# A change to a kernel

A Trainium2 kernel in raw Bass. Each change is traced through the code before it is run; then its result is given, and at the end why.

## The inputs

From the reference program:

~~~python
kernel_name = 'mk_audio_tower_d4_tok_audfeat256_r4_b3e719'
~~~

The reference program's inputs, by name, type and shape:

~~~text
x: float32 [16, 250, 64]
L0_tok_W_qry: float32 [64, 64]
L0_tok_W_key: float32 [64, 64]
L0_tok_v: float32 [64]
L0_tok_b: float32 [64]
L0_attn_Wq: float32 [64, 64]
L0_attn_bq: float32 [64]
L0_attn_Wk: float32 [64, 64]
L0_attn_bk: float32 [64]
L0_attn_Wv: float32 [64, 64]
L0_attn_bv: float32 [64]
L0_ffn_attention_mask: float32 [8, 1, 1, 1024]
L0_ffn_wr: float32 [64, 1]
L0_ffn_br: float32 [1]
L0_ffn_w1: float32 [64, 256]
L0_ffn_b1: float32 [256]
L0_ffn_w2: float32 [256, 64]
L0_ffn_b2: float32 [64]
L1_attn_Wqkv: float32 [192, 64]
L1_attn_bqkv: float32 [192]
L1_attn_Wproj: float32 [64, 64]
L1_attn_bproj: float32 [64]
L1_attn_temperature: float32 [1, 8, 1, 1]
L1_ffn_Wr: float32 [64, 64]
L1_ffn_br: float32 [64]
L1_ffn_W1: float32 [64, 64, 128]
L1_ffn_b1: float32 [64, 128]
L1_ffn_W2: float32 [64, 128, 64]
L1_ffn_b2: float32 [64, 64]
L2_attn_W_Q: float32 [64, 64]
L2_attn_W_K: float32 [64, 64]
L2_attn_W_V: float32 [64, 64]
L2_ffn_Wr: float32 [64, 8]
L2_ffn_br: float32 [8]
L2_ffn_W1: float32 [8, 64, 64]
L2_ffn_b1: float32 [8, 64]
L2_ffn_g1: float32 [8, 64]
L2_ffn_be1: float32 [8, 64]
L2_ffn_m1: float32 [8, 64]
L2_ffn_v1: float32 [8, 64]
L2_ffn_W2: float32 [8, 64, 64]
L2_ffn_b2: float32 [8, 64]
L2_ffn_g2: float32 [8, 64]
L2_ffn_be2: float32 [8, 64]
L2_ffn_m2: float32 [8, 64]
L2_ffn_v2: float32 [8, 64]
L2_ffn_Wo: float32 [8, 64, 64]
L2_ffn_bo: float32 [8, 64]
L3_attn_ln_gamma: float32 [64]
L3_attn_ln_beta: float32 [64]
L3_attn_Wq: float32 [64, 64]
L3_attn_bq: float32 [64]
L3_attn_Wk: float32 [64, 64]
L3_attn_bk: float32 [64]
L3_attn_Wv: float32 [64, 64]
L3_attn_bv: float32 [64]
L3_attn_Wpos: float32 [64, 64]
L3_attn_bpos: float32 [64]
L3_attn_Wo: float32 [64, 64]
L3_attn_bo: float32 [64]
L3_attn_u_bias: float32 [1, 4, 1, 16]
L3_attn_v_bias: float32 [1, 4, 1, 16]
L3_ffn_W1: float32 [64, 256]
L3_ffn_b1: float32 [256]
L3_ffn_Wg: float32 [256, 8]
L3_ffn_bg: float32 [8]
L3_ffn_Wd: float32 [8, 256, 64]
L3_ffn_bd: float32 [8, 64]
~~~

## The kernel

This version passes the check below. Parts that the changes do not touch are left out, as marked.

~~~python
from contextlib import ExitStack
import numpy as np
import concourse.bass as bass
from concourse import mybir
F32 = mybir.dt.float32
I32 = mybir.dt.int32
U32 = mybir.dt.uint32
BF16 = mybir.dt.bfloat16
ALU = mybir.AluOpType
ACT = mybir.ActivationFunctionType
AX = mybir.AxisListType
SEQS, FRAMES, FEAT, WINDOW = 16, 250, 64, 9
POS = FRAMES - WINDOW + 1
PAIRS = SEQS // 2
COLS = PAIRS * POS
TILE = POS // 2
TILES = 2 * PAIRS
CHUNK = 4 * TILE
CHUNKS = COLS // CHUNK
# ... lines 20 to 22 left out
def chunk(c):
    return slice(c * CHUNK, (c + 1) * CHUNK)
def tile(j):
    return slice(j * TILE, (j + 1) * TILE)
class Stage:
# ... lines 28 to 38 left out
    def sb(self, name, shape, dt=F32):
        return self.ctx.enter_context(self.nc.sbuf_tensor(f"{self.name}_{name}", shape, dt))
    def sem(self, name):
        self.sems.append(self.nc.alloc_semaphore(f"{self.name}_{name}"))
        return self.sems[-1]
# ... lines 44 to 52 left out
        for name, (group, r, at, k) in where.items():
# ... lines 54 to 65 left out
def layer_norm(nc, name, h, x, w, ps, group=None):
# ... lines 67 to 122 left out
def window_attention(nc, x_dram, h, w, ps):
    with Stage(nc, "win") as s:
# ... lines 125 to 131 left out
        total = s.sb("total", [TILE, TILES * 2])
# ... lines 133 to 136 left out
        sum_ready, hidden_ready, scores_ready, scores_kept = s.sem("sum_ready"), s.sem("hidden_ready"), s.sem("scores_ready"), s.sem("scores_kept")
        turned, top_ready, less_top, exp_ready = s.sem("turned"), s.sem("top_ready"), s.sem("less_top"), s.sem("exp_ready")
# ... lines 139 to 142 left out
        with nc.Block() as block:
# ... lines 144 to 170 left out
                    mm = pe.transpose(ps[4][0:TILE, 18 * j:18 * j + 18], scores[:, tile(j)], w["ident"][0:18, 0:18])
# ... lines 172 to 174 left out
                    mm = pe.transpose(ps[j // 4][0:18, tile(j % 4)], token[:, 2 * j:2 * j + 2, :], w["ident"][0:TILE, 0:TILE])
# ... lines 176 to 187 left out
            def _(act):
# ... lines 189 to 198 left out
                for c in range(CHUNKS):
                    act.wait_ge(scores_ready, c + 1)
                    act.activation(scores[:, chunk(c)], ps[c][32 * c:32 * c + 18, :CHUNK], ACT.Copy).then_inc(scores_kept, 1)
# ... lines 202 to 204 left out
                for c in range(CHUNKS):
                    act.wait_ge(rows_turned, c + 1)
                    act.activation(weight_rows[0:18, chunk(c)], ps[c][0:18, :CHUNK], ACT.Copy).then_inc(rows_kept, 1)
            @block.vector
            def _(dve):
# ... lines 210 to 214 left out
                for o in range(WINDOW):
                    dve.tensor_tensor(hidden[:, o], query[:], key[:, :, o:o + POS], ALU.add).then_inc(sum_ready, 1)
                dve.wait_ge(turned, 1)
                got = ps[4][0:TILE, 0:18 * TILES].rearrange("p (a o) -> p a o", o=WINDOW)
                dve.tensor_reduce(top[:], got, AX.X, ALU.max).then_inc(top_ready, 1)
                dve.wait_ge(top_ready, 1)
                dve.tensor_tensor(token[:], got, top[:].unsqueeze(2).to_broadcast([TILE, 2 * TILES, WINDOW]), ALU.subtract).then_inc(less_top, 1)
                dve.wait_ge(exp_ready, 1)
                dve.tensor_reduce(total[:], token[:], AX.X, ALU.add).then_inc(total_ready, 1)
                dve.wait_ge(total_ready, 1)
                dve.reciprocal(top[:], total[:]).then_inc(inverse_ready, 1)
# ... lines 226 to 252 left out
def batch_axis_attention(nc, h, x, w, ps):
    blocks, hd = 8, 8
    with Stage(nc, "mix") as s:
# ... lines 256 to 260 left out
        total = s.sb("total", [TILE, 2 * blocks])
        inverse = s.sb("inverse", [TILE, 2 * blocks])
# ... lines 263 to 266 left out
        qkv_ready, qkv_kept = s.sem("qkv_ready"), s.sem("qkv_kept")
        q_top, q_less, q_exp, q_total, q_inverse, q_scaled = (
            s.sem(n) for n in ("q_top", "q_less", "q_exp", "q_total", "q_inverse", "q_scaled"))
        key_entry_ready, key_entry_kept, value_entry_ready, value_entry_kept = (
            s.sem(n) for n in ("key_entry_ready", "key_entry_kept", "value_entry_ready", "value_entry_kept"))
        key_top_ready, key_exp, key_inverse_ready, key_scaled = (
            s.sem(n) for n in ("key_top_ready", "key_exp", "key_inverse_ready", "key_scaled"))
        value_row_ready, value_row_kept, key_row_ready, key_row_kept = (
            s.sem(n) for n in ("value_row_ready", "value_row_kept", "key_row_ready", "key_row_kept"))
        q_entry_ready, q_entry_kept, context_ready, context_kept = (
            s.sem(n) for n in ("q_entry_ready", "q_entry_kept", "context_ready", "context_kept"))
        mixed_ready, mixed_kept, back_ready, h_ready = (s.sem(n) for n in ("mixed_ready", "mixed_kept", "back_ready", "h_ready"))
# ... lines 279 to 281 left out
        with nc.Block() as block:
            @block.tensor
            def _(pe):
# ... lines 285 to 288 left out
                def turn(name, first, ready):
                    for b in range(4):
                        for k in range(4):
                            src = pos_major[name][:, b // 2, 4 * (b % 2) + k].rearrange("p r j -> p (r j)")
                            mm = pe.transpose(ps[first + b][:, tile(k)], src, w["ident"][0:TILE, 0:TILE])
                        mm.then_inc(ready, 1)
# ... lines 295 to 297 left out
                            mm = pe.transpose(ps[first + b][0:TILE, 128 * k:128 * k + 128], entry_major[name][:, tile(4 * b + k)], w["ident"])
# ... lines 299 to 328 left out
                for j in range(TILES):
                    src = mixed[:, j % 2, 2 * (j // 2):2 * (j // 2) + 2].rearrange("p r h j -> p (r h j)")
                    mm = pe.transpose(ps[j // 4][:, tile(j % 4)], src, w["ident"][0:TILE, 0:TILE])
                    if j % 4 == 3:
                        mm.then_inc(back_ready, 1)
            @block.scalar
            def _(act):
                for b in range(4):
                    act.wait_ge(key_entry_ready, b + 1)
                    act.activation(entries("key", b), ps[b][:, :CHUNK].rearrange("p (k c) -> p k c", k=4), ACT.Copy).then_inc(key_entry_kept, 1)
# ... lines 339 to 345 left out
                for b in range(4):
                    act.wait_ge(key_row_ready, b + 1)
                    act.activation(row_major["key"][:, 4 * b:4 * b + 4, :], ps[b][0:TILE, :].rearrange("p (k e) -> p k e", k=4), ACT.Copy).then_inc(key_row_kept, 1)
                for b in range(4):
                    act.wait_ge(q_entry_ready, b + 1)
                    act.activation(entries("query", b), ps[4 + b][:, :CHUNK].rearrange("p (k c) -> p k c", k=4), ACT.Copy).then_inc(q_entry_kept, 1)
                for n in range(2):
                    act.wait_ge(context_ready, n + 1)
                    act.activation(context[:, 4 * n:4 * n + 4, :], ps[n][:].rearrange("p (a n) -> p a n", a=4), ACT.Copy).then_inc(context_kept, 1)
            @block.vector
            def _(dve):
                for j in range(TILES):
                    dve.wait_ge(qkv_ready, j + 1)
                    for i, n in enumerate(("query", "key", "value")):
                        got = ps[j % 8][0:TILE, 128 * i:128 * i + 128].rearrange("p (a h j) -> p h a j", a=2, h=blocks)
                        bias = w["mix_qkvb"][0:TILE, 64 * i:64 * i + 64].rearrange("p (h j) -> p h j", h=blocks).unsqueeze(2).to_broadcast([TILE, blocks, 2, hd])
                        dve.tensor_tensor(pos_major[n][:, j % 2, :, 2 * (j // 2):2 * (j // 2) + 2], got, bias, ALU.add).then_inc(qkv_kept, 1)
# ... lines 363 to 369 left out
                for b in range(4):
                    dve.wait_ge(value_entry_ready, b + 1)
                    dve.tensor_copy(entries("value", b), ps[4 + b][:, :CHUNK].rearrange("p (k c) -> p k c", k=4)).then_inc(value_entry_kept, 1)
                dve.wait_ge(q_exp, 1)
                dve.tensor_reduce(total[:], wide, AX.X, ALU.add).then_inc(q_total, 1)
                dve.wait_ge(q_total, 1)
                dve.reciprocal(inverse[:], total[:]).then_inc(q_inverse, 1)
                dve.wait_ge(q_inverse, 1)
                dve.tensor_scalar(top[:], inverse[:], float(SEQS * hd) ** 0.5, None, ALU.mult).then_inc(q_inverse, 1)
                dve.wait_ge(key_exp, blocks)
                dve.reciprocal(key_inverse[:], key_total[:]).then_inc(key_inverse_ready, 1)
# ... lines 381 to 386 left out
                for b in range(4):
                    dve.wait_ge(value_row_ready, b + 1)
                    dve.tensor_copy(row_major["value"][:, 4 * b:4 * b + 4, :], ps[4 + b][0:TILE, :].rearrange("p (k e) -> p k e", k=4)).then_inc(value_row_kept, 1)
                for t in range(2):
                    for n in range(2):
                        dve.wait_ge(mixed_ready, 2 * t + n + 1)
                        dst = mixed[:, t, :, 4 * n:4 * n + 4].rearrange("p r h j -> p h r j")
                        dve.tensor_copy(dst, ps[4 + 2 * t + n][0:TILE, :].rearrange("p (h r j) -> p h r j", h=4, r=SEQS)).then_inc(mixed_kept, 1)
                for c in range(CHUNKS):
                    dve.wait_ge(back_ready, c + 1)
                    dve.tensor_tensor(h[:, chunk(c)], h[:, chunk(c)], ps[c][:, :CHUNK], ALU.add).then_inc(h_ready, 1)
                dve.wait_ge(h_ready, CHUNKS)
def top_half_ffn(nc, h, x, w, ps):
    kept_tokens = max(1, int(0.5 * POS)) - 1
    with Stage(nc, "cap") as s:
# ... lines 402 to 410 left out
        score_ready, score_kept, score_spread = s.sem("score_ready"), s.sem("score_kept"), s.sem("score_spread")
        counted, rank_ready, gate_ready = s.sem("counted"), s.sem("rank_ready"), s.sem("gate_ready")
        gate_spread, gate_kept = s.sem("gate_spread"), s.sem("gate_kept")
        up_ready, up_kept, down_ready = s.sem("up_ready"), s.sem("up_kept"), s.sem("down_ready")
        gated, h_plus_x, h_ready = s.sem("gated"), s.sem("h_plus_x"), s.sem("h_ready")
        with nc.Block() as block:
            @block.tensor
            def _(pe):
# ... lines 419 to 422 left out
                for b in range(8):
                    for k in range(4):
                        j = 4 * (b % 4) + k
                        mm = pe.transpose(ps[b][0:TILE, tile(k)], score[:, j, b // 4].unsqueeze(1).to_broadcast([TILE, TILE]), w["ident"][0:TILE, 0:TILE])
# ... lines 427 to 435 left out
                for c in range(CHUNKS):
                    for k in range(4):
                        mm = pe.transpose(ps[c][:, tile(k)], gate_wide[:, 4 * c + k].rearrange("p a f -> p (a f)"), w["ident"][0:TILE, 0:TILE])
# ... lines 439 to 447 left out
            def _(act):
# ... lines 449 to 452 left out
                for c in range(CHUNKS):
                    act.wait_ge(gate_spread, c + 1)
                    act.activation(gate_f[:, chunk(c)], ps[c][:, :CHUNK], ACT.Copy).then_inc(gate_kept, 1)
            @block.vector
            def _(dve):
# ... lines 458 to 483 left out
                for c in range(CHUNKS):
                    dve.wait_ge(gated, c + 1)
                    dve.tensor_tensor(h[:, chunk(c)], h[:, chunk(c)], out[:, chunk(c)], ALU.add).then_inc(h_ready, 1)
                dve.wait_ge(h_ready, CHUNKS)
            @block.gpsimd
            def _(pool):
                pool.tensor_tensor(h[:], h[:], x[:], ALU.add).then_inc(h_plus_x, 1)
def taylor_attention(nc, h, x, w, ps):
    heads, hd, feats, group = 8, 8, 45, 8
    eps = 1e-12
    scale = float(hd) ** 0.25
    seqs = 2 * TILES
    with Stage(nc, "tay") as s:
# ... lines 497 to 518 stand in the diff
            flat = phi.rearrange("p a h f -> p (a h) f")
            at = 0
            for i in range(hd):
                k = hd - i
                last = eng.tensor_tensor(flat[:, :, at:at + k], flat[:, :, 36 + i:37 + i].to_broadcast([TILE, n * heads, k]),
                                         flat[:, :, 36 + i:44], ALU.mult)
                at += k
                last.then_inc(done, 1)
        with nc.Block() as block:
            @block.tensor
            def _(pe):
                for j in range(TILES):
# ... lines 531 to 585 stand in the diff
                act.activation(squares, qkv[:, 0:2].rearrange("p i j a f -> p i (j a) f"), ACT.Square).then_inc(squared, 1)
                act.wait_ge(norm2_ready, 1)
                act.activation(norm[:, 0], norm2[:, 0], ACT.Sqrt, scale=scale * scale).then_inc(norm_ready, 1)
# ... lines 589 to 602 stand in the diff
                    dve.wait_ge(qkv_ready, j + 1)
                    dve.tensor_tensor(qkv[:, :, j].rearrange("p i a f -> p i (a f)"), ps[j % 8][0:TILE, 0:384].rearrange("p (i f) -> p i f", i=3),
                                      w["tay_qkvb"][0:TILE, :].rearrange("p (i f) -> p i f", i=3), ALU.add).then_inc(qkv_kept, 1)
                dve.wait_ge(squared, 1)
                dve.tensor_reduce(norm2[:].rearrange("p i a h -> p (i a h)"), squares.rearrange("p i a (h e) -> p (i a h) e", e=hd), AX.X, ALU.add).then_inc(norm2_ready, 1)
                dve.wait_ge(norm_ready, 2)
                dve.tensor_scalar(norm[:], norm[:], eps, None, ALU.max).then_inc(norm_safe, 1)
                dve.wait_ge(norm_safe, 1)
                dve.reciprocal(norm2[:], norm[:]).then_inc(norm_inverse, 1)
                dve.wait_ge(norm_inverse, 1)
                dve.tensor_scalar(factor[:, 1], norm2[:, 1], scale, None, ALU.mult).then_inc(factor_ready, 1)
                dve.scalar_tensor_tensor(factor[:, 0], norm2[:, 0], scale * scale, w["tay_temp"][0:TILE, :].unsqueeze(1).to_broadcast([TILE, seqs, heads]),
                                         ALU.mult, ALU.mult).then_inc(factor_ready, 1)
                dve.wait_ge(factor_ready, 2)
# ... lines 617 to 647 stand in the diff
                    lo = group * n
                    pool.tensor_tensor(phi_q[:, n % 2, :, :, 36:44], vectors(0, lo, group),
                                       factor[:, 0, lo:lo + group].unsqueeze(3).to_broadcast([TILE, group, heads, hd]), ALU.mult).then_inc(query_unit, 1)
                    pool.wait_ge(query_unit, n + 1)
                    products(pool, phi_q[:, n % 2], group, query_products)
def expert_routing(nc, x, w, ps, r):
    cols = 2 * TILES
    tokens = r["tokens"]
    with Stage(nc, "route") as s:
        token_major = s.sb("token_major", [TILE, cols, FEAT])
        logits = s.sb("logits", [TILE, cols, EXPERTS])
        best = s.sb("best", [TILE, cols, 8])
        best_at = s.sb("best_at", [TILE, cols, 8], U32)
# ... lines 661 to 666 left out
        before = s.sb("before", [TILE, EXPERTS, cols], BF16)
        keep = s.sb("keep", [TILE, EXPERTS, cols], BF16)
        earlier = s.sb("earlier", [TILE, TILE], BF16)
# ... lines 670 to 681 left out
        split = s.sb("split", [TILE, 2, cols * 2])
# ... lines 683 to 687 left out
        (logits_ready, logits_kept, token_ready, token_kept, best_ready, index_ready, chosen_ready, gap_ready, ratio_ready,
         gates_ready, hot_ready, picked_ready, consts_ready, running_ready, before_ready, counts_ready, count_steps, prefix_ready,
         places_ready, product_ready, slot_ready, split_ready, hot_tiles, source_ready, low_kept, expert_turned, expert_kept,
         combine_ready, combine_turned, combine_kept, stored) = (s.sem(n) for n in (
# ... lines 692 to 694 left out
             "combine_ready combine_turned combine_kept stored").split())
        with nc.Block() as block:
            @block.tensor
            def _(pe):
# ... lines 699 to 702 left out
                for j in range(TILES):
                    mm = pe.transpose(ps[4 + j // 4][0:TILE, 128 * (j % 4):128 * (j % 4) + 128], x[:, tile(j)], w["ident"])
# ... lines 705 to 715 left out
                pe.transpose(ps[4][0:1, 128:256], expert_col[:], w["ident"]).then_inc(expert_turned, 1)
# ... lines 717 to 726 left out
                    mm = pe.transpose(ps[j // 4][:, tile(j % 4)], combine[:, 2 * j:2 * j + 2].rearrange("p a e -> p (a e)"), w["ident"][0:TILE, 0:TILE])
# ... lines 728 to 730 left out
            def _(act):
                act.activation(earlier[:], w["moe_tri"][0:TILE, :], ACT.Copy).then_inc(consts_ready, 1)
                act.activation(ones[:], w["moe_ones"][0:TILE, :], ACT.Copy).then_inc(consts_ready, 1)
                for b in range(4):
                    act.wait_ge(token_ready, b + 1)
                    act.activation(token_major[:, 8 * b:8 * b + 8].rearrange("p a f -> p (a f)"), ps[4 + b][0:TILE, :], ACT.Copy).then_inc(token_kept, 1)
# ... lines 737 to 739 left out
                act.activation(r["expert"][:], ps[4][0:1, 128:256], ACT.Copy).then_inc(expert_kept, 1)
                act.wait_ge(source_ready, 4)
                act.activation(low_digit[:], ps[6][:, 0:128], ACT.Copy).then_inc(low_kept, 1)
                for c in range(CHUNKS):
                    act.wait_ge(combine_turned, c + 1)
                    act.activation(r["combine_t"][:, chunk(c)], ps[c][:, :CHUNK], ACT.Copy).then_inc(combine_kept, 1)
            @block.vector
            def _(dve):
# ... lines 748 to 767 left out
                dve.reciprocal(r["gates"][:, 0], denominator[:]).then_inc(gates_ready, 1)
# ... lines 769 to 810 left out
                dve.tensor_copy(split[:], split_i[:]).then_inc(split_ready, 1)
                dve.wait_ge(split_ready, 3)
                iota = w["iota"][0:TILE, :].unsqueeze(1).to_broadcast([TILE, cols, 128])
                for half in range(2):
# ... lines 815 to 817 left out
                    dve.tensor_tensor(lane_hot, iota, split[:, 0, mine].unsqueeze(2).to_broadcast([TILE, cols, 128]), ALU.is_equal).then_inc(hot_tiles, 1)
                    dve.tensor_tensor(tile_hot, iota, split[:, 1, mine].unsqueeze(2).to_broadcast([TILE, cols, 128]), ALU.is_equal).then_inc(hot_tiles, 1)
# ... lines 820 to 842 left out
def expert_tables(nc, w, ps, r, experts_in):
    ring, group = 8, 4
    rounds = TABLE_TILES // ring
    with Stage(nc, "table") as s:
# ... lines 847 to 852 left out
        rows_here = s.sem("rows_here")
        rows_turned, rows_kept, hidden_ready, hidden_kept, hidden_turned, hidden_t_kept, out_ready, out_kept, ones_ready = (
            s.sem(n) for n in "rows_turned rows_kept hidden_ready hidden_kept hidden_turned hidden_t_kept out_ready out_kept ones_ready".split())
        stored = [s.sem(f"stored{g}") for g in range(2)]
        w1, w2 = r["w1"], r["w2"]
        table = r["table"].rearrange("(t l) f -> l t f", l=128)
        with nc.Block() as block:
# ... lines 860 to 867 left out
            def _(pe):
# ... lines 869 to 894 left out
                def second_product(i, step):
                    registers, expert = experts_of(i, step)
                    for g in range(2):
# ... lines 898 to 901 left out
                        mm.then_inc(out_ready, 1)
# ... lines 903 to 910 left out
                pe.wait_ge(ones_ready, 1)
# ... lines 912 to 920 left out
            def _(dve):
                dve.memset(rows_t[FEAT:FEAT + 1], 1.0).then_inc(ones_ready, 1)
# ... lines 923 to 936 left out
            def _(act):
# ... lines 938 to 941 left out
                def keep_out(i):
                    for g in range(2):
                        act.wait_ge(out_ready, i * 2 + (g + 1))
# ... lines 945 to 962 left out
def expert_sum(nc, h, w, ps, r):
    cols = 2 * TILES
    with Stage(nc, "sum") as s:
        rows_in = s.sb("rows_in", [TILE, cols, 2, FEAT])
        total = s.sb("total", [TILE, cols, FEAT])
        gathered = [s.pool_dma_sem(f"gathered{c}") for c in range(CHUNKS)]
        scaled, total_ready, out_ready, h_ready = s.sem("scaled"), s.sem("total_ready"), s.sem("out_ready"), s.sem("h_ready")
# ... lines 970 to 997 left out
                        mm = pe.matmul(ps[c][:, tile(k)], total[:, 2 * j:2 * j + 2].rearrange("p a f -> p (a f)"), w["ident"][0:TILE, 0:TILE],
                                       start=False, stop=(k == 3), skip_group_check=True)
# ... lines 1000 to 1019 left out
def retention(nc, h, x, w, ps):
    wide = POS + TILE
    with Stage(nc, "ret") as s:
        query = s.sb("query", [128, COLS])
        key = s.sb("key", [128, COLS])
        turned = s.sb("turned", [128, 2, COLS])
        value = s.sb("value", [TILE, TILES, 128])
        kept = s.sb("kept", [TILE, 4, wide])
        (q_ready, q_scaled, rotated, value_ready, value_kept, score_ready, score_kept, out_ready, h_ready) = (
            s.sem(n) for n in "q_ready q_scaled rotated value_ready value_kept score_ready score_kept out_ready h_ready".split())
        with nc.Block() as block:
            @block.tensor
            def _(pe):
# ... lines 1033 to 1045 left out
                def scores(q):
# ... lines 1047 to 1050 left out
                    at = POS * p
                    pe.matmul(ps[4 + q % 4][0:TILE, 0:POS], key[half, tile(2 * p)], query[half, at:at + POS], start=True, stop=True)
                    pe.matmul(ps[4 + q % 4][0:TILE, POS:wide], key[half, tile(2 * p + 1)], query[half, at + TILE:at + POS], start=True, stop=True).then_inc(score_ready, 1)
                def outputs(q):
                    p, a = q // 2, q % 2
                    pe.wait_ge(score_kept, q + 1)
                    dst = ps[p // 2][64 * a:64 * a + 64, POS * (p % 2):POS * (p % 2) + POS]
                    pe.matmul(dst, value[:, 2 * p, 64 * a:64 * a + 64], kept[:, q % 4, 0:POS], start=True, stop=False)
                    pe.matmul(dst[:, TILE:], value[:, 2 * p + 1, 64 * a:64 * a + 64], kept[:, q % 4, POS:wide], start=False, stop=True).then_inc(out_ready, 1)
# ... lines 1060 to 1096 left out
def soft_mixture(nc, h, x, w, ps):
    experts = 8
    with Stage(nc, "mixture") as s:
# ... lines 1100 to 1103 left out
        total = s.sb("total", [TILE, 2])
        inverse = s.sb("inverse", [TILE, 2])
# ... lines 1106 to 1117 left out
        def norm(name, layer):
            at = experts * (2 * "g b m v e".split().index(name) + layer)
# ... lines 1120 to 1130 left out
                        mm = pe.transpose(ps[4 + b][:, tile(k)], gate[:, k % 2, 2 * b + k // 2].unsqueeze(1).to_broadcast([TILE, 128]), w["ident"][0:TILE, 0:TILE])
                    mm.then_inc(gate_spread, 1)
                for t in range(2):
                    mm = pe.transpose(ps[1][0:experts, tile(t)], gate[:, t], w["ident"][0:TILE, 0:TILE])
# ... lines 1135 to 1230 left out
def relative_attention(nc, h, x, w, ps):
    heads, hd, reach, near = 4, 16, 30, TILE + 29
    first_near = [0, POS - near]
    with Stage(nc, "rel") as s:
# ... lines 1235 to 1238 left out
        value = s.sb("value", [TILE, TILES, 2 * heads, 2 * hd])
# ... lines 1240 to 1251 left out
        total = s.sb("total", [TILE, 3, heads])
        inverse = s.sb("inverse", [TILE, 3, heads])
# ... lines 1254 to 1263 left out
        with nc.Block() as block:
# ... lines 1265 to 1339 left out
            def _(pool):
# ... lines 1341 to 1343 left out
                for n in range(heads * CHUNKS):
                    hh, c = n // CHUNKS, n % CHUNKS
                    pool.wait_ge(turn_scaled, 2 * n + 2)
                    pool.tensor_tensor(turn_a[:, hh, chunk(c)], turn_a[:, hh, chunk(c)], turn_b[:, n % 2], ALU.add).then_inc(turned, 1)
# ... lines 1348 to 1350 left out
        with nc.Block() as block:
            @block.tensor
            def _(pe):
# ... lines 1354 to 1372 left out
                            mm = pe.transpose(ps[4 + b][0:TILE, tile(k)], scores[:, u % 3, 2 * b + k // 2, tile(k % 2)], w["ident"][0:TILE, 0:TILE])
# ... lines 1374 to 1392 left out
                for c in range(CHUNKS):
                    for a in range(2):
                        mm = pe.matmul(ps[c][64 * a:64 * a + 64, :CHUNK], w["rel_o"], mixed[:, a, chunk(c)], start=True, stop=True, tile_position=(0, 64 * a))
                    mm.then_inc(out_ready, 1)
            @block.scalar
            def _(act):
                def exps(u):
# ... lines 1400 to 1402 left out
                    for hh in range(heads):
                        row = scores[:, u % 3, hh]
                        act.activation(row, row, ACT.Exp, bias=top[:, u % 3, hh:hh + 1], accum_out=total[:, u % 3, hh:hh + 1]).then_inc(exp_ready, 1)
                def keep_probs(u):
                    for b in range(2):
# ... lines 1408 to 1410 left out
                        act.activation(probs_t[:, u % 2, b], ps[4 + b][0:TILE, :CHUNK], ACT.Copy).then_inc(prob_kept, 1)
                def keep_mixed(u):
                    p, a, t = unit[u]
                    act.wait_ge(mixed_ready, u + 1)
                    act.activation(mixed[:, a, tile(2 * p + t)], ps[6 + u % 2][:, 0:TILE], ACT.Copy).then_inc(mixed_kept, 1)
# ... lines 1416 to 1423 left out
            def _(dve):
                def keep_scores(u):
                    p, a, t = unit[u]
                    j, at = 2 * p + t, first_near[t]
# ... lines 1428 to 1451 left out
                def invert(u):
# ... lines 1453 to 1455 left out
                    dve.reciprocal(inverse[:, u % 3], total[:, u % 3]).then_inc(inverse_ready, 1)
# ... lines 1457 to 1463 left out
                for c in range(CHUNKS):
                    dve.wait_ge(out_ready, c + 1)
                    dve.scalar_tensor_tensor(h[:, chunk(c)], ps[c][:, :CHUNK], w["rel_ob"], h[:, chunk(c)], ALU.add, ALU.add).then_inc(h_ready, 1)
                dve.wait_ge(h_ready, CHUNKS)
            @block.gpsimd
            def _(pool):
                for u in range(units):
                    pool.wait_ge(inverse_ready, u + 1)
                    pool.tensor_tensor(scores[:, u % 3], scores[:, u % 3], inverse[:, u % 3].unsqueeze(2).to_broadcast([TILE, heads, POS]), ALU.mult).then_inc(prob_ready, 1)
def best_expert_ffn(nc, h, x, w, ps, out_dram):
    experts, blocks = 8, 2
    cols = 2 * TILES
    with Stage(nc, "top1") as s:
# ... lines 1477 to 1480 left out
        total = s.sb("total", [TILE, cols])
        inverse = s.sb("inverse", [TILE, cols])
# ... lines 1483 to 1486 left out
        (up_ready, up_kept, logits_ready, steps, exp_ready, gate_turned, gate_kept, y_ready, y_scaled, rest_ready, y_summed,
         final_ready, stored) = (s.sem(n) for n in (
             "up_ready up_kept logits_ready steps exp_ready gate_turned gate_kept y_ready y_scaled rest_ready y_summed final_ready stored").split())
        with nc.Block() as block:
            @block.tensor
            def _(pe):
# ... lines 1493 to 1503 left out
                def experts_of(n):
                    if n >= 4:
                        pe.wait_ge(y_scaled, n - 3)
                    for m in range(blocks):
                        mm = pe.matmul(ps[4 + n % 4][0:TILE, :], hidden[:, m, n % 2, tile(n // 2)], w["top_d"][:, 512 * m:512 * m + 512], start=(m == 0), stop=(m == 1))
                    mm.then_inc(y_ready, 1)
# ... lines 1510 to 1516 left out
                        mm = pe.transpose(ps[b % 4][0:experts, tile(k)], prob[:, 4 * b + k], w["ident"][0:TILE, 0:TILE])
                    mm.then_inc(gate_turned, 1)
                pe.wait_ge(gate_kept, 8)
                for n in range(cols):
# ... lines 1521 to 1524 left out
                    pe.matmul(ps[n % 4][0:TILE, 0:FEAT], h[:, tile(n // 2)], w["ident"][:, 64 * (n % 2):64 * (n % 2) + 64], start=False, stop=True).then_inc(rest_ready, 1)
            @block.scalar
            def _(act):
# ... lines 1528 to 1533 left out
                for b in range(8):
                    act.wait_ge(gate_turned, b + 1)
                    act.activation(gate_t[:, 4 * b:4 * b + 4], ps[b % 4][0:experts, :CHUNK].rearrange("p (k n) -> p k n", k=4), ACT.Copy).then_inc(gate_kept, 1)
            @block.vector
            def _(dve):
# ... lines 1539 to 1546 left out
                dve.tensor_reduce(total[:], prob[:], AX.X, ALU.add).then_inc(steps, 1)
                dve.wait_ge(steps, 4)
                dve.reciprocal(inverse[:], total[:]).then_inc(steps, 1)
                dve.wait_ge(steps, 5)
                dve.tensor_tensor(prob[:], prob[:], inverse[:].unsqueeze(2).to_broadcast(wide), ALU.mult).then_inc(steps, 1)
# ... lines 1552 to 1564 left out
                for n in range(cols):
                    dve.wait_ge(y_ready, n + 1)
                    if n >= 4:
                        dve.wait_ge(y_summed, n - 3)
                    dve.tensor_tensor(scaled[:, n % 4], ps[4 + n % 4][0:TILE, :].rearrange("p (e f) -> p e f", e=experts),
                                      prob[:, n].unsqueeze(2).to_broadcast([TILE, experts, FEAT]), ALU.mult).then_inc(y_scaled, 1)
                    dve.wait_ge(y_scaled, n + 1)
# ... lines 1572 to 1578 left out
            def _(sp):
                for p in range(PAIRS):
# ... lines 1581 to 1587 left out
def diagonal(a):
    k, n = a.shape
    out = np.zeros((2 * k, 2 * n), a.dtype)
    out[:k, :n] = a
    out[k:, n:] = a
    return out
def column(v):
    return both(v.reshape(-1, 1))
def rows(v, n=128):
    return np.broadcast_to(v.reshape(1, -1), (n, v.size))
def parts(i):
    f = np.float32
    out = []
    def add(group, name, a):
        out.append((group, name, np.ascontiguousarray(a, dtype=f)))
    half = np.arange(128) // 64
    add(0, "ident", np.eye(128, dtype=f))
    add(1, "win_q", diagonal(i["L0_tok_W_qry"]))
    add(1, "win_k", diagonal(i["L0_tok_W_key"]))
    add(1, "win_b", column(i["L0_tok_b"]))
    v = np.zeros((128, WINDOW, 18), f)
# ... lines 1609 to 1611 left out
    add(1, "win_v", v.reshape(128, -1))
    sel = np.zeros((128, WINDOW, 128), f)
# ... lines 1614 to 1616 left out
    add(1, "win_out", sel.reshape(128, -1))
    add(0, "mean", (half[:, None] == half[None, :]) / 64.0)
    var = np.zeros((128, TILES, 32), f)
    outm = np.zeros((128, TILES, 128), f)
# ... lines 1621 to 1624 left out
    add(0, "var_rows", var.reshape(128, -1))
    add(0, "rows_out", outm.reshape(128, -1))
    add(0, "ln_eps", np.full((128, 1), LN_EPS))
    add(2, "mix_qkv", np.concatenate([diagonal(i[f"L0_attn_W{n}"].T) for n in "qkv"], 1))
    add(2, "mix_qkvb", rows(np.concatenate([i[f"L0_attn_b{n}"] for n in "qkv"])))
    add(2, "cap_r", diagonal(i["L0_ffn_wr"]))
    add(2, "cap_br", rows(i["L0_ffn_br"]))
    add(2, "cap_1", diagonal(i["L0_ffn_w1"]))
    add(2, "cap_b1", i["L0_ffn_b1"].reshape(2, 128).T)
    w2 = np.zeros((128, 2, 2, 2, 64), f)
    for a in range(2):
        w2[:, a, :, a, :] = i["L0_ffn_w2"].reshape(2, 128, 64).transpose(1, 0, 2)
    add(2, "cap_2", w2.reshape(128, -1))
    add(2, "cap_b2", column(i["L0_ffn_b2"]))
    n = np.arange(POS)
    add(2, "cap_earlier", np.concatenate([n[None, :] < (t * TILE + np.arange(TILE))[:, None] for t in range(2)], 1))
    add(3, "tay_qkv", np.concatenate([diagonal(i["L1_attn_Wqkv"][64 * n:64 * n + 64].T) for n in range(3)], 1))
    add(3, "tay_qkvb", rows(np.concatenate([np.concatenate([i["L1_attn_bqkv"][64 * n:64 * n + 64]] * 2) for n in range(3)])))
    add(3, "tay_temp", rows(i["L1_attn_temperature"]))
    coef = []
# ... lines 1645 to 1655 stand in the diff
    add(4, "moe_b2", diagonal(i["L1_ffn_b2"]))
    n = np.arange(TILE)
    add(4, "moe_tri", n[:, None] < n[None, :])
    add(4, "moe_ones", np.ones((128, 128)))
    add(0, "iota", rows(np.arange(128)))
    add(0, "iota_p", np.arange(128).reshape(-1, 1))
    add(4, "moe_high", (n // 2).reshape(-1, 1))
    add(4, "moe_low", (n % 2)[:, None] * 32 + np.repeat(np.arange(32), 2)[None, :])
    swap = np.arange(64) ^ 1
    add(5, "ret_q", diagonal(i["L2_attn_W_Q"]))
    add(5, "ret_qs", diagonal(i["L2_attn_W_Q"][:, swap]))
    add(5, "ret_k", diagonal(i["L2_attn_W_K"]))
    add(5, "ret_ks", diagonal(i["L2_attn_W_K"][:, swap]))
    add(5, "ret_v", diagonal(i["L2_attn_W_V"]))
# ... lines 1670 to 1673 left out
    sign = np.tile(np.array([-1, 1], f), 32)[:, None]
# ... lines 1675 to 1684 left out
    for n, name in ((1, "W1"), (2, "W2"), (3, "Wo")):
        add(6, f"soft_{n}", np.concatenate([diagonal(a) for a in i["L2_ffn_" + name]], 1))
    add(6, "bn", np.concatenate([both(i[f"L2_ffn_{n}{layer}"].T) for n in ("g", "b", "m", "v", "be") for layer in (1, 2)], 1))
# ... lines 1688 to 1690 left out
    for n in "qkv":
        add(7, "rel_" + n, diagonal(i[f"L3_attn_W{n}"].T))
    wo = np.zeros((4, 32, 64), f)
    wo[:, :16] = i["L3_attn_Wo"].T.reshape(4, 16, 64)
    add(7, "rel_o", wo.reshape(128, 64))
    u, v = (np.ascontiguousarray(i[f"L3_attn_{n}_bias"]).reshape(64) for n in "uv")
# ... lines 1697 to 1702 left out
    add(7, "rel_pos_t", np.concatenate([wpos.T] * 2, 1))
    omega = np.exp(np.arange(0, 64, 2) * (-np.log(10000.0) / 64))
    ends = np.zeros((64, 2))
# ... lines 1706 to 1710 left out
    h8 = np.zeros((128, 8))
# ... lines 1712 to 1714 left out
    add(7, "rel_pos", np.concatenate([diagonal(a) for a in cut], 1))
    add(7, "rel_pos_s", np.concatenate([diagonal(a[:, swap]) for a in cut], 1))
# ... lines 1717 to 1734 left out
def pack(i):
    where, blocks, at, groups = {}, [], 0, {}
    for group, name, a in sorted(parts(i), key=lambda p: p[0]):
# ... lines 1738 to 1744 left out
    return np.concatenate(blocks, 1), where, [groups[g] for g in sorted(groups)]
# ... lines 1746 to 1755 left out
        ps = [ctx.enter_context(nc.psum_tensor(f"bank{b}", [128, 512], F32)) for b in range(8)]
# ... lines 1757 to 1791 left out
~~~

## The check

Each version is built for the chip and then run in the instruction-level simulator with its race detector on. The run must end, and the outputs must be finite and agree with the reference within bounds. A version can fail by a data race, a semaphore race, a deadlock, NaN or inf, wrong values, a read of memory that it has not written, or a refusal by the build. The simulator fills memory that was never written with NaN and refuses most reads of bytes that still belong to an earlier tile.

## Change 1, to the kernel above

~~~diff
--- before.py
+++ after.py
@@ -497,22 +497,24 @@
         qkv = s.sb("qkv", [TILE, 3, TILES, 2, FEAT])
         phi_k = s.sb("phi_k", [TILE, seqs, heads, feats])
         phi_q = s.sb("phi_q", [TILE, 2, group, heads, feats])
-        value = s.sb("value", [TILE, seqs, heads, hd + 1])
+        value_wide = s.sb("value", [TILE, seqs * heads * (hd + 1) + 14])
+        value = value_wide[:, 0:seqs * heads * (hd + 1)].rearrange("p (a h e) -> p a h e", a=seqs, h=heads)
         norm2 = s.sb("norm2", [TILE, 2, seqs, heads])
         norm = s.sb("norm", [TILE, 2, seqs, heads])
         factor = s.sb("factor", [TILE, 2, seqs, heads])
-        kv = s.sb("kv", [90, SEQS, 4, 18])
+        kv_turned = s.sb("kv_turned", [128, SEQS, 90])
+        kv = s.sb("kv", [90, SEQS, 128])
         phi_t = s.sb("phi_t", [90, 4, 4, TILE])
-        inverse = s.sb("inverse", [TILE, 2, 4 * heads])
-        y = s.sb("y", [TILE, TILES, 2, heads, hd])
-        y_f = s.sb("y_f", [128, COLS])
+        inverse = s.sb("inverse", [128, 2, CHUNK])
+        y = s.sb("y", [128, 2, CHUNK])
+        y_scaled = s.sb("y_scaled", [128, 2, CHUNK])
         squares = phi_k[:].rearrange("p a h f -> p (a h f)")[:, 0:2 * seqs * FEAT].rearrange("p (i a f) -> p i a f", i=2, a=seqs)
         (qkv_ready, qkv_kept, squared, norm2_ready, norm_ready, norm_safe, norm_inverse, factor_ready, value_ready, ones_ready,
-         key_unit, query_unit, key_products, query_products, kv_ready, kv_kept, turned, turned_kept, y_ready, y_inverse, y_kept,
-         back_ready, back_kept, out_ready, h_ready) = (s.sem(n) for n in (
+         key_unit, query_unit, key_products, query_products, kv_ready, kv_kept, kv_back, kv_masked, turned, turned_kept, y_ready,
+         y_kept, sum_ready, y_inverse, y_done, out_ready, h_ready) = (s.sem(n) for n in (
              "qkv_ready qkv_kept squared norm2_ready norm_ready norm_safe norm_inverse factor_ready value_ready ones_ready "
-             "key_unit query_unit key_products query_products kv_ready kv_kept turned turned_kept y_ready y_inverse y_kept "
-             "back_ready back_kept out_ready h_ready").split())
+             "key_unit query_unit key_products query_products kv_ready kv_kept kv_back kv_masked turned turned_kept y_ready "
+             "y_kept sum_ready y_inverse y_done out_ready h_ready").split())
         def vectors(i, lo, n):
             return qkv[:, i].rearrange("p j a (h e) -> p (j a) h e", h=heads)[:, lo:lo + n]
         def products(eng, phi, n, done):
@@ -531,55 +533,68 @@
                     if j >= 8:
                         pe.wait_ge(qkv_kept, j - 7)
                     pe.matmul(ps[j % 8][0:TILE, 0:384], x[:, tile(j)], w["tay_qkv"], start=True, stop=True).then_inc(qkv_ready, 1)
-                pe.wait_ge(key_products, hd)
-                pe.wait_ge(ones_ready, 4)
+                pe.wait_ge(ones_ready, 5)
                 pe.wait_ge(value_ready, 1)
                 pe.wait_ge(qkv_kept, TILES)
                 for n in range(4):
+                    pe.wait_ge(key_products, hd * (n // 2 + 1))
                     for k in range(4):
                         p, a = 2 * n + k // 2, k % 2
-                        for g in range(4):
-                            for t in range(2):
-                                col = 2 * (2 * p + t) + a
-                                mm = pe.matmul(ps[n][0:90, 72 * k + 18 * g:72 * k + 18 * g + 18],
-                                               phi_k[:, col, 2 * g:2 * g + 2].rearrange("p h f -> p (h f)"),
-                                               value[:, col, 2 * g:2 * g + 2].rearrange("p h f -> p (h f)"), start=(t == 0), stop=(t == 1))
+                        for t in range(2):
+                            col = 2 * (2 * p + t) + a
+                            for g in range(4):
+                                at = 72 * col + 18 * g
+                                mm = pe.matmul(ps[n][32 * g:32 * g + 32, 90 * k:90 * k + 90], value_wide[:, at:at + 32],
+                                               phi_k[:, col, 2 * g:2 * g + 2].rearrange("p h f -> p (h f)"), start=(t == 0), stop=(t == 1), tile_position=(0, 32 * g))
                     mm.then_inc(kv_ready, 1)
-                def outputs(col):
-                    p, k = col // 4, col % 4
-                    pe.wait_ge(turned_kept, col + 1)
-                    if k == 0:
-                        pe.wait_ge(kv_kept, p // 2 + 1)
-                        if p == 0:
-                            pe.wait_ge(kv_kept, 4)
-                        if p >= 4:
-                            pe.wait_ge(y_kept, p - 3)
-                    for g in range(4):
-                        mm = pe.matmul(ps[p % 4][0:TILE, 72 * k + 18 * g:72 * k + 18 * g + 18], phi_t[:, col % 4, g, :],
-                                       kv[:, 2 * p + col % 2, g, :], start=True, stop=True)
-                    mm.then_inc(y_ready, 1)
-                for col in range(seqs):
+                for n in range(4):
+                    pe.wait_ge(kv_kept, n + 1)
+                    for k in range(4):
+                        mm = pe.transpose(ps[4 + n][0:90, 128 * k:128 * k + 128], kv_turned[:, 4 * n + k], w["ident"])
+                    mm.then_inc(kv_back, 1)
+                def turn(col):
                     if col % group == 0:
                         pe.wait_ge(query_products, hd * (col // group + 1))
-                    if col >= 4:
+                    if col < 4:
+                        pe.wait_ge(kv_masked, col + 1)
+                    else:
                         pe.wait_ge(turned_kept, col - 3)
                     for g in range(4):
                         mm = pe.transpose(ps[4 + col % 4][0:90, tile(g)],
                                           phi_q[:, (col // group) % 2, col % group, 2 * g:2 * g + 2].rearrange("p h f -> p (h f)"),
                                           w["ident"][0:TILE, 0:TILE])
                     mm.then_inc(turned, 1)
+                def outputs(col):
+                    c, k, a = col // group, col % group // 2, col % 2
+                    pe.wait_ge(turned_kept, col + 1)
+                    if k == 0 and c >= 2:
+                        pe.wait_ge(h_ready, c - 1)
+                        pe.wait_ge(y_inverse, 2 * (c - 2) + a + 1)
+                    for g in range(4):
+                        mm = pe.matmul(ps[2 * (c % 2) + a][32 * g:32 * g + 32, tile(k)], kv[:, 2 * (col // 4) + a, 32 * g:32 * g + 32], phi_t[:, col % 4, g, :],
+                                       start=True, stop=True, tile_position=(0, 32 * g))
+                    mm.then_inc(y_ready, 1)
+                def sums(u):
+                    pe.wait_ge(y_kept, u + 1)
+                    pe.matmul(ps[u % 4][:, :CHUNK], w["tay_sum"], y[:, u % 2], start=True, stop=True).then_inc(sum_ready, 1)
+                def project(c):
+                    pe.wait_ge(y_done, 2 * c + 2)
+                    for a in range(2):
+                        pe.matmul(ps[2 * (c % 2)][64 * a:64 * a + 64, :CHUNK], w["tay_o"], y_scaled[:, a], start=True, stop=True, tile_position=(0, 64 * a)).then_inc(out_ready, 1)
+                for col in range(seqs + 2):
+                    if col < seqs:
+                        turn(col)
                     if col >= 2:
                         outputs(col - 2)
-                outputs(seqs - 2)
-                outputs(seqs - 1)
-                pe.wait_ge(y_kept, PAIRS)
-                for j in range(TILES):
-                    mm = pe.transpose(ps[4 + j // 4][:, tile(j % 4)], y[:, j].rearrange("p a h e -> p (a h e)"), w["ident"][0:TILE, 0:TILE])
-                    if j % 4 == 3:
-                        mm.then_inc(back_ready, 1)
-                for c in range(CHUNKS):
-                    pe.wait_ge(back_kept, c + 1)
-                    pe.matmul(ps[c][:, :CHUNK], w["tay_o"], y_f[:, chunk(c)], start=True, stop=True).then_inc(out_ready, 1)
+                    if col % group == 3 and col >= group:
+                        sums(2 * (col // group) - 2)
+                        sums(2 * (col // group) - 1)
+                    if col % group == 1 and col >= 2 * group:
+                        project(col // group - 2)
+                project(CHUNKS - 2)
+                sums(2 * CHUNKS - 2)
+                sums(2 * CHUNKS - 1)
+                project(CHUNKS - 1)
             @block.scalar
             def _(act):
                 act.wait_ge(qkv_kept, TILES)
@@ -589,14 +604,24 @@
                 act.activation(norm[:, 1], norm2[:, 1], ACT.Sqrt).then_inc(norm_ready, 1)
                 act.wait_ge(ones_ready, 2)
                 act.activation(value[:, :, :, 1:], vectors(2, 0, seqs), ACT.Copy, scale=1.0 / POS).then_inc(value_ready, 1)
+                for n in range(4):
+                    act.wait_ge(kv_ready, n + 1)
+                    act.activation(kv_turned[:, 4 * n:4 * n + 4], ps[n][:, 0:360].rearrange("p (s f) -> p s f", f=90), ACT.Copy).then_inc(kv_kept, 1)
+                def keep_y(u):
+                    act.wait_ge(y_ready, group * (u // 2) + group - 1 + u % 2)
+                    if u >= 2:
+                        act.wait_ge(y_done, u - 1)
+                    act.activation(y[:, u % 2], ps[u % 4][:, :CHUNK], ACT.Copy).then_inc(y_kept, 1)
                 for col in range(seqs):
+                    if col % group == 2 and col >= group:
+                        keep_y(2 * (col // group) - 2)
+                        keep_y(2 * (col // group) - 1)
                     act.wait_ge(turned, col + 1)
                     if col >= 4:
                         act.wait_ge(y_ready, col - 3)
                     act.activation(phi_t[:, col % 4], ps[4 + col % 4][0:90, :CHUNK].rearrange("p (g n) -> p g n", g=4), ACT.Copy).then_inc(turned_kept, 1)
-                for c in range(CHUNKS):
-                    act.wait_ge(back_ready, c + 1)
-                    act.activation(y_f[:, chunk(c)], ps[4 + c][:, :CHUNK], ACT.Copy).then_inc(back_kept, 1)
+                keep_y(2 * CHUNKS - 2)
+                keep_y(2 * CHUNKS - 1)
             @block.vector
             def _(dve):
                 for j in range(TILES):
@@ -617,31 +642,36 @@
                 dve.wait_ge(ones_ready, 1)
                 dve.tensor_tensor(phi_k[:, :, :, 36:44], vectors(1, 0, seqs), factor[:, 1].unsqueeze(3).to_broadcast([TILE, seqs, heads, hd]), ALU.mult).then_inc(key_unit, 1)
                 dve.wait_ge(key_unit, 1)
-                products(dve, phi_k[:], seqs, key_products)
+                for n in range(2):
+                    products(dve, phi_k[:, seqs // 2 * n:seqs // 2 * n + seqs // 2], seqs // 2, key_products)
                 for n in range(4):
-                    dve.wait_ge(kv_ready, n + 1)
-                    dve.tensor_tensor(kv[:, 4 * n:4 * n + 4].rearrange("p s g f -> p (s g) f"), ps[n][0:90, 0:288].rearrange("p (s f) -> p s f", f=18),
-                                      w["tay_coef"][0:90, :].unsqueeze(1).to_broadcast([90, 16, 18]), ALU.mult).then_inc(kv_kept, 1)
-                for p in range(PAIRS):
-                    dve.wait_ge(y_ready, 4 * p + 4)
-                    got = ps[p % 4][0:TILE, 0:288].rearrange("p (n e) -> p n e", e=hd + 1)
-                    dve.reciprocal(inverse[:, p % 2].unsqueeze(2), got[:, :, 0:1]).then_inc(y_inverse, 1)
-                    dve.wait_ge(y_inverse, p + 1)
-                    dve.tensor_tensor(y[:, 2 * p:2 * p + 2].rearrange("p j a h e -> p (j a h) e"), got[:, :, 1:],
-                                      inverse[:, p % 2].unsqueeze(2).to_broadcast([TILE, 4 * heads, hd]), ALU.mult).then_inc(y_kept, 1)
-                for c in range(CHUNKS):
-                    dve.wait_ge(out_ready, c + 1)
-                    dve.scalar_tensor_tensor(h[:, chunk(c)], ps[c][:, :CHUNK], w["tay_ob"], h[:, chunk(c)], ALU.add, ALU.add).then_inc(h_ready, 1)
+                    dve.wait_ge(kv_back, n + 1)
+                    dve.tensor_tensor(kv[:, 4 * n:4 * n + 4], ps[4 + n][0:90, :].rearrange("p (s f) -> p s f", f=128),
+                                      w["tay_coef"][0:90, :].unsqueeze(1).to_broadcast([90, 4, 128]), ALU.mult).then_inc(kv_masked, 1)
+                def add_chunk(c):
+                    dve.wait_ge(out_ready, 2 * c + 2)
+                    dve.scalar_tensor_tensor(h[:, chunk(c)], ps[2 * (c % 2)][:, :CHUNK], w["tay_ob"], h[:, chunk(c)], ALU.add, ALU.add).then_inc(h_ready, 1)
+                for u in range(2 * CHUNKS):
+                    if u >= 2 and u % 2 == 0:
+                        add_chunk(u // 2 - 1)
+                    dve.wait_ge(sum_ready, u + 1)
+                    dve.reciprocal(inverse[:, u % 2], ps[u % 4][:, :CHUNK]).then_inc(y_inverse, 1)
+                    dve.wait_ge(y_inverse, u + 1)
+                    if u >= 2:
+                        dve.wait_ge(out_ready, u - u % 2)
+                    dve.tensor_tensor(y_scaled[:, u % 2], y[:, u % 2], inverse[:, u % 2], ALU.mult).then_inc(y_done, 1)
+                add_chunk(CHUNKS - 1)
                 dve.wait_ge(h_ready, CHUNKS)
             @block.gpsimd
             def _(pool):
                 pool.wait_ge(norm2_ready, 1)
                 pool.memset(phi_k[:, :, :, 44:45], 1.0).then_inc(ones_ready, 1)
                 pool.memset(value[:, :, :, 0:1], 1.0 / POS).then_inc(ones_ready, 1)
+                pool.memset(value_wide[:, seqs * heads * (hd + 1):], 0.0).then_inc(ones_ready, 1)
                 pool.memset(phi_q[:, 0, :, :, 44:45], 1.0).then_inc(ones_ready, 1)
                 pool.memset(phi_q[:, 1, :, :, 44:45], 1.0).then_inc(ones_ready, 1)
                 pool.wait_ge(factor_ready, 2)
-                pool.wait_ge(ones_ready, 4)
+                pool.wait_ge(ones_ready, 5)
                 for n in range(seqs // group):
                     if n >= 2:
                         pool.wait_ge(turned, group * (n - 1))
@@ -1645,11 +1675,17 @@
     for a in range(8):
         coef += [0.5] + [1.0] * (7 - a)
     coef += [8.0 ** 0.5] * 8 + [8.0]
-    m = np.zeros((2, 45, 2, 9), f)
+    m = np.zeros((2, 45, 4, 32), f)
     for a in range(2):
-        m[a, :, a, :] = np.array(coef)[:, None]
-    add(3, "tay_coef", m.reshape(90, 18))
-    add(3, "tay_o", diagonal(i["L1_attn_Wproj"].T))
+        m[a, :, :, 9 * a:9 * a + 9] = np.array(coef)[:, None, None]
+    add(3, "tay_coef", m.reshape(90, 128))
+    wo = np.zeros((4, 32, 64), f)
+    wo[:, 1:9], wo[:, 10:18] = (i["L1_attn_Wproj"].T.reshape(4, 2, 8, 64)[:, n] for n in range(2))
+    add(3, "tay_o", wo.reshape(128, 64))
+    total = np.zeros((128, 4, 32), f)
+    for g in range(4):
+        total[32 * g, g, :], total[32 * g, g, 9:18], total[32 * g + 9, g, 9:18] = 1, 0, 1
+    add(3, "tay_sum", total.reshape(128, 128))
     add(3, "tay_ob", column(i["L1_attn_bproj"]))
     add(4, "moe_r", diagonal(i["L1_ffn_Wr"]))
     add(4, "moe_br", rows(i["L1_ffn_br"]))
~~~

### Trace

1. Hunks in order.
 - Buffers: `value_wide` (2304 + 14 columns) with `value` a view; `kv_turned`, `kv` [90, 16, 128], `inverse`, `y` and `y_scaled` [128, 2, 484]; `y_f` goes.
 - Semaphores: `kv_back`, `kv_masked`, `sum_ready`, `y_done` added; `back_*` removed.
 - PE: key-value product turned, four column tiles per bank (banks 0-3); transposes to banks 4-7; `turn`, `outputs`, `sums`, `project` and a new driver loop.
 - ACT: keeps `kv_turned`, `keep_y`.
 - DVE: products in two halves, mask, reciprocal/scale, `add_chunk`.
 - Pool: a fifth memset; ones count 4 to 5.
 - Host: `tay_coef` [90, 128], `tay_o` [128, 64], new `tay_sum` [128, 128].

2. Bounds and initialisation of `value_wide`. The largest `at` is 72*31 + 54 = 2286, and +32 gives 2318 = 2304 + 14. Columns 1..8 of each head come from ACT (`value_ready`), column 0 and the 14-column tail from Pool memsets. PE waits `ones_ready` 5 and `value_ready` 1. Every byte read is written, so the surplus 14 stationary columns are finite.

3. Does the key half split match? `products` increments once per `i`, so 8 per call. For n = 0, 1, p runs 0..3 and col = 2*(2p+t)+a reaches at most 15, the first half; PE waits 8. For n = 2, 3 it waits 16. The counts agree.

4. Accumulation in bank n: within quadrant g the order is k=0 t=0 (start), t=1 (add), then k=1 t=0. The Trainium skill's PSUM page says a starting matmul clears the bits of the whole bank in its quadrant, but not the data. Each 90-column group is closed before the next start, so its sum survives. The four g are different quadrants. 4*90 = 360 columns fit in 512.

5. Turning back: ACT reads `ps[n][:, 0:360]` after `kv_ready` n+1; all 128 partitions were written by the four 32-row outputs. PE transposes [128, 90] into `ps[4 + n][0:90, 128k:...]` after `kv_kept` n+1; those banks were freed by `qkv_kept` 16. DVE masks after `kv_back` n+1. Index 4n+k equals 2p+a, which is what `outputs` reads as `2 * (col // 4) + a`. `turn(0..3)` waits `kv_masked` 1..4, which frees banks 4..7; `outputs(0)` follows `turn(2)`, so the first kv quarter is ready.

6. Host constants: the mask keeps rows 45a.. against columns 9a..9a+8 of each 32. `tay_sum` assigns left to right: row 32g ones everywhere, then 0 in 9:18, then row 32g+9 ones there. Columns 18..31 divide zero by head 0's denominator, hence finite. `wo` places heads 2g and 2g+1 at rows 1:9 and 10:18. The arithmetic is consistent.

7. ACT `keep_y(u)` waits `y_ready` 8*(u//2)+7+u%2. For u=0 that is 7, meaning outputs 0..6, the last a=0 column of chunk 0; for u=1 it is 8. `y_done` u-1 guards the `y` slot. `sums(u)` overwrites bank u%4 only after `y_kept` u+1.

8. First trips of the PE loop. col=11: `sums(0)`, `sums(1)`; ACT kept them at its col=10 once `y_ready` reached 8 (outputs(7) at PE col=9). col=17: `project(0)` waits `y_done` 2, writes bank 0, and `out_ready` becomes 2. col=18: `outputs(16)` waits `h_ready` 1, given by `add_chunk(0)` at DVE u=2, and `y_inverse` 1. No cycle appears.

9. Middle trips. col=19: sums 2, 3. col=25: `project(1)`, bank 2, `out_ready` 4. col=26: `outputs(24)` waits `h_ready` 2 from `add_chunk(1)`. col=27: sums 4, 5. These progress.

10. Last trips: does the loop end before or after chunk 2 is projected? `for col in range(seqs + 2)` gives col 0..33. At col=33, 33 % 8 = 1 and 33 >= 16, so `project(col // group - 2)` is `project(4 - 2)` = `project(2)`. The loop then ends and `project(CHUNKS - 2)` is again `project(2)`. It runs twice.

11. Consequence in bank 0. The first `project(2)` waits `y_done` 6, writes `ps[0]` and brings `out_ready` to 6. DVE, having finished u=5, enters u=6 and calls `add_chunk(2)`, which waits `out_ready` 6 and reads `ps[0][:, :CHUNK]`. The second `project(2)` waits only `y_done` 6, already met, and issues two more matmuls into `ps[0]` directly behind the first pair. No wait stands between that write and DVE's read: PE does not wait `h_ready` 3 there. So a PE write and a DVE read of one bank and the same quadrants are unordered. The skill's PSUM page states that such an overlap is an error that hardware does not arbitrate.

12. Is the second pair at least harmless to `y_scaled`? DVE's u=6 write needs `sum_ready` 7, from `sums(6)`, issued after both projections, and matmuls complete in order. That access closes; the bank 0 access does not.

13. A second consequence. `out_ready` reaches 8 after the duplicate. `add_chunk(3)` waits `out_ready` 8, which is met without `project(3)`. It follows DVE's u=7 and reads `ps[2]`, which holds the sums of u=6, while `project(3)`, released by `y_done` 8, writes `ps[2]`. That is another unordered pair, and values would also be wrong in chunk 3.

14. Space: the stage grows from 137600 to 142424 bytes per partition, small; the other residents are partly left out, so no total is formed. Operands: Pool touches SBUF only, and each DVE instruction here takes at most one PSUM tensor.

15. Weighing: the indices, masks and earlier waits hold. The duplicated `project(2)` is certain from the loop bounds. Its rewrite of bank 0 against `add_chunk(2)` is met first, then the bank 2 race and the wrong last chunk. No deadlock precedes it, since the duplicate only adds increments. The forecast is a data race on PSUM.

Verdict before the run: it fails with a data race (chance of passing: 3 in 100).

### Result

The version failed with a data race.

~~~text
PsumBankConflict: PSUM bank conflict (core 0): DVE READ(bank0) and the earlier PE WRITE(bank0) both use PSUM bank 0, partitions 0-31, and nothing orders them: the earlier instruction is PE instruction #889 and engine DVE is only synchronized with PE instructions through #888.
Prior Instruction I-2130 :  PE Matmult wait:S[tay_y_done]>=6 out=[dt.float32@bank0_set:[[512, 64], [1, 484]]] in=[dt.float32@tay_y_scaled_set:[[968, 128], [1, 484]], dt.float32@weights2_set+904:[[3297, 128], [1, 64]]] start_tensor_calc=True stop_tensor_calc=True tile_size=(128, 64) tile_position=(0, 0)  update:S[tay_out_ready]++1
Current Instruction I-2374 : DVE TensorScalarPtr wait:S[tay_out_ready]>=6 out=[dt.float32@h_set+968:[[1936, 128], [1, 484]]] in=[dt.float32@bank0_set:[[512, 128], [1, 484]], dt.float32@weights2_set+1096:[[3297, 128], [1, 1]], dt.float32@h_set+968:[[1936, 128], [1, 484]]] op0=AluOpType.add reverse0=False op1=AluOpType.add reverse1=False apply_transpose=False is_tensor_scalar_addr=False is_scalar_tensor_tensor=True is_tensor_tensor_scan=False negate_second_output=False  update:S[tay_h_ready]++1
~~~

## Trying a fix

Steps 10 and 11 found this fault. PE #889, I-2130, is the first matmul of the second `project(2)`; I-2374 is `add_chunk(2)`, synchronized only through #888. The repair must issue each projection once, so the call after the loop goes; step 13's hazard goes too.

~~~diff
--- before.py
+++ after.py
@@ -592,5 +592,4 @@
                     if col % group == 1 and col >= 2 * group:
                         project(col // group - 2)
-                project(CHUNKS - 2)
                 sums(2 * CHUNKS - 2)
                 sums(2 * CHUNKS - 1)
~~~

The loop projects chunks 0, 1 and 2 at col 17, 25 and 33, and the tail chunk 3, so `out_ready` ends at 8 and each `add_chunk` counts its own pair. `sums(6)` and `sums(7)` use banks 2 and 3, away from the bank 0 read. The tail waits need nothing from the removed call. What remains is a wrong constant or a value bound that the race hid; the mask and weight arithmetic agree. Chance of passing: 91 in 100.

The patched version passed the check.

The run confirms that projecting chunk 2 once removes the bank 0 race and that nothing behind it fails the check; the patched version was not run on a chip. The patch cures the fault, with no added wait, and gives up no part of the change. Another place to mend is the loop's condition: adding `col < seqs` would leave chunk 2 to the tail call. That was not run.

## Why change 1 failed

The deciding rule comes from the PSUM page of the Trainium skill: two engines on one bank and quadrant at once raise `PSUM_COLLISION`, and colliding reads mostly return wrong data. A chip would be exposed to that harm if the two overlap (not run).

Before the change, one loop, `for c in range(CHUNKS)`, issued every projection, each once and into its own `ps[c]`, so an `out_ready` of c+1 meant chunk c and no later projection wrote its bank.

The trace in hindsight. The forecast was right. Steps 10 and 11 decided it and hold when recounted.

The result settles which fault is met first. Step 13's second fault, `add_chunk(3)` released by an `out_ready` of 8 that the repeat supplied, was never reached (not run). The patched version does not have it, since `out_ready` reaches 8 there only through `project(3)`.

Step 14 formed no space total because other residents are partly left out; the version reached the race check, so space did not stop it.

To carry over. When a software-pipelined loop is followed by tail calls, run its last trip by hand and list which indices the loop has already issued; a repeated call also advances its counting semaphore, so later waits on that count stop meaning what they did.
